# A change to a kernel

A Trainium2 kernel in Tile for eight cores. Each change is traced through the code before it is run; then its result is given, and at the end why.

## The inputs

From the reference program:

~~~python
kernel_name = 'mk_hybrid_d1_jaxref_r8_0e3858'
~~~

The reference program's inputs, by name, type and shape, before any split over the cores:

~~~text
L0_attn_a_hidden_states: bfloat16 [4, 1024, 128]
L0_attn_a_Wq: bfloat16 [128, 128]
L0_attn_a_bq: bfloat16 [128]
L0_attn_a_Wk: bfloat16 [128, 128]
L0_attn_a_bk: bfloat16 [128]
L0_attn_a_Wv: bfloat16 [128, 128]
L0_attn_a_bv: bfloat16 [128]
L0_attn_a_Wo: bfloat16 [128, 128]
L0_attn_a_bo: bfloat16 [128]
L0_attn_b_Wq: bfloat16 [128, 128]
L0_attn_b_bq: bfloat16 [128]
L0_attn_b_Wk: bfloat16 [128, 128]
L0_attn_b_bk: bfloat16 [128]
L0_attn_b_Wv: bfloat16 [128, 128]
L0_attn_b_bv: bfloat16 [128]
L0_attn_b_Wo: bfloat16 [128, 128]
L0_attn_b_bo: bfloat16 [128]
L0_ffn_gate_w: bfloat16 [32, 128]
L0_ffn_gate_bias: bfloat16 [32]
L0_ffn_expert_gate: bfloat16 [32, 64, 128]
L0_ffn_expert_up: bfloat16 [32, 64, 128]
L0_ffn_expert_down: bfloat16 [32, 128, 64]
L0_ffn_shared_gate: bfloat16 [128, 128]
L0_ffn_shared_up: bfloat16 [128, 128]
L0_ffn_shared_down: bfloat16 [128, 128]
~~~

## The kernel

This version passes the check below. Parts that the changes do not touch are left out, as marked.

~~~python
from contextlib import ExitStack
import numpy as np
import ml_dtypes
import concourse.bass as bass
import concourse.tile as tile
from concourse import mybir
from concourse.libnrt import (
    PhysicalAddress,
    get_dma_mask_from_physical,
    logical_to_physical_core_id,
)
from concourse.kernels.custom_comms.operand import DstId, remote_transfer
F32 = mybir.dt.float32
F32R = mybir.dt.float32r
BF16 = mybir.dt.bfloat16
F16 = mybir.dt.float16
I32 = mybir.dt.int32
ACT = mybir.ActivationFunctionType
ALU = mybir.AluOpType
AX = mybir.AxisListType
NC = 8
S, E = 1024, 128
OWN = 512
LH, RH = 25, 9
NK = LH + OWN + RH
QB = 86
NB = 6
SCALE = 8.0 ** -0.5
NEG = -1e30
SAFE = 60.0
def input_shard_spec():
    return {"L0_attn_a_hidden_states": (("core_a", "core_b"), None, None)}
def _block(b):
    nq = min(QB, OWN - QB * b)
    return nq, nq + LH + RH
# ... lines 36 to 48 left out
def _window_table():
    i = (np.arange(2)[:, None, None] * OWN + np.arange(OWN)[None, :, None])
    j = i - LH + np.arange(LH + RH + 1)[None, None, :]
    cs = i // 10 * 10
    ok = ((j >= cs) & (j < np.minimum(cs + 10, S))) | ((j >= i - 25) & (j < cs))
    ok &= (j >= 0) & (j < S)
    return np.where(ok, 0.0, NEG).reshape(2, 8, 64 * (LH + RH + 1)).astype(ml_dtypes.bfloat16)
def _const_f32():
    c = np.zeros((128, 148), np.float32)
    c[:, :128] = np.eye(128)
    for j in range(4):
        c[:, 128 + j] = (np.arange(128) // 8) % 4 == j
    c[:, 132:] = np.arange(128)[:, None] // 8 == np.arange(16)
    return c
def kernel(tc, ins, outs):
# ... lines 64 to 66 left out
    V, A, P, T = nc.vector, nc.scalar, nc.gpsimd, nc.tensor
# ... lines 68 to 73 left out
    with (
        nc.allow_low_precision(reason="fp16/bf16 operands with fp32 accumulation"),
        nc.allow_non_contiguous_dma(reason="small bias loads"),
        tc.tile_pool(name="const", bufs=1) as cp,
        tc.tile_pool(name="work", bufs=2) as wp,
        tc.tile_pool(name="big", bufs=1) as bp,
        tc.tile_pool(name="rot3", bufs=3) as rp,
        tc.tile_pool(name="epool", bufs=5) as ep,
        tc.tile_pool(name="dram", bufs=2, space=bass.MemoryType.DRAM) as dp,
        tc.tile_pool(name="ps_s", bufs=3, space=bass.MemoryType.PSUM) as pss,
        tc.tile_pool(name="ps_m", bufs=1, space=bass.MemoryType.PSUM) as psm,
        tc.tile_pool(name="ps_a", bufs=1, space=bass.MemoryType.PSUM) as psa,
        ExitStack() as ctx,
    ):
        xs = bp.tile([128, OWN], F16, name="xs")
        xr = bp.tile([128, OWN], F16, name="xr")
        gas = [bp.tile([128, 8, 2, E], BF16, name=f"ga{hx}") for hx in range(2)]
        ctx.enter_context(tc.manual_schedule())
        xo = cp.tile([128, 4, E], BF16, name="xo")
# ... lines 93 to 95 left out
        xh = cp.tile([LH + RH, E], BF16, name="xh")
        cf = cp.tile([128, 148], F32, name="cf")
# ... lines 98 to 101 left out
        nhalf = cp.tile([128, 8], F32, name="nhalf")
        V.memset(nhalf[:], -0.5)
        idb = cp.tile([128, 128], BF16, name="idb")
        hblk = cp.tile([128, 16], BF16, name="hblk")
        ones = cp.tile([16, 128], F32, name="ones")
        V.memset(ones[:], 1.0)
        consts = cp.tile([128, 2], F32, name="consts")
# ... lines 109 to 114 left out
        def load_w(eng, k):
            w = cp.tile([g(k).shape[0], 128], BF16, name=k + "_n")
            eng.dma_start(out=w[:], in_=g(k)[:, :])
            wn[k] = w
# ... lines 119 to 121 left out
        mk = cp.tile([128, NB, 128], BF16, name="mk")
# ... lines 123 to 125 left out
        bcol_b = cp.tile([128, 4], BF16, name="bcol_b")
        bcols = ("attn_a_bq", "attn_a_bv", "attn_b_bq", "attn_b_bk")
        nc.sync.dma_start(out=bcol_b[:, 0:1], in_=g(bcols[0])[:].unsqueeze(1))
        brow = cp.tile([128, 3, 128], BF16, name="brow")
        brows = ("attn_a_bo", "attn_b_bo", "attn_b_bv")
        dperm = dp.tile([16, 128, 2, 64], BF16, name="dperm")
# ... lines 132 to 134 left out
        egT = cp.tile([128, 16, 128], BF16, name="egT")
        nc.sync.dma_start_transpose(
            egT[:].rearrange("p e i -> p (e i)"), g("ffn_expert_gate").rearrange("e i h -> (e i) h"))
        euT = cp.tile([128, 16, 128], BF16, name="euT")
        nc.sync.dma_start_transpose(
            euT[:].rearrange("p e i -> p (e i)"), g("ffn_expert_up").rearrange("e i h -> (e i) h"))
        edT = cp.tile([128, 16, 128], BF16, name="edT")
        nc.sync.dma_start_transpose(
            edT[:].rearrange("p e h -> p (e h)"), dperm[:].rearrange("e h s i -> (e h) (s i)"))
        gb_b = cp.tile([128, 32], BF16, name="gb_b")
        def late_loads():
            nc.gpsimd.dma_start(out=bcol_b[:, 1:2], in_=g(bcols[1])[:].unsqueeze(1))
            nc.gpsimd.dma_start(out=brow[:, 0], in_=g(brows[0])[:].unsqueeze(0).to_broadcast([128, 128]))
            for i in range(2, 4):
                nc.gpsimd.dma_start(out=bcol_b[:, i:i + 1], in_=g(bcols[i])[:].unsqueeze(1))
            nc.gpsimd.dma_start(out=gb_b[:], in_=g("ffn_gate_bias")[:].unsqueeze(0).to_broadcast([128, 32]))
            for k in small[3:]:
                load_w(nc.sync, k)
            for i, k in list(enumerate(brows))[1:]:
                nc.sync.dma_start(out=brow[:, i], in_=g(k)[:].unsqueeze(0).to_broadcast([128, 128]))
        def transpose_w(keys, dts, copy=V.tensor_copy):
            pb = pss.tile([128, 2, 512], F32, name="s")[:, 0].bitcast(BF16)
            for i, k in enumerate(keys):
                n = g(k).shape[0]
                T.transpose(pb[:, 128 * i:128 * i + n], wn[k][:], idb[:n, :n])
            for i, (k, dt) in enumerate(zip(keys, dts)):
                n = g(k).shape[0]
                w = cp.tile([128, n], dt, name=k)
                copy(w[:], pb[:, 128 * i:128 * i + n])
                wT[k] = w
        def keep_warm(ps, n):
            for i in range(n):
                T.matmul(ps, lhsT=idb[:], rhs=idb[:].unsqueeze(1).to_broadcast([128, 4, 128]),
                         start=True, stop=True, skip_group_check=True)
        def ln_stats(src, n, t):
            st = wp.tile([128, 4, 6], F32, name="ln_st")
            mv = wp.tile([128, 4, 2], F32, name="ln_mv", bufs=4)
            for i in range(t):
                V.bn_stats(st[:n, i], src[:n, i])
            for i in range(t):
                V.bn_aggr(mv[:n, i], st[:n, i])
            rr = wp.tile([128, 4], F32, name="ln_rr", bufs=4)
            P.tensor_scalar(rr[:n, :t], mv[:n, :t, 1], 1e-5, 1.0, ALU.add, ALU.mult)
            P.tensor_tensor(rr[:n, :t], rr[:n, :t], nhalf[:n, :t], ALU.pow)
            return mv, rr
        def ln_apply(dst, src, n, t, mvrr):
            mv, rr = mvrr
            for i in range(t):
                V.tensor_scalar(dst[:n, i], src[:n, i], mv[:n, i, 0:1], rr[:n, i:i + 1],
                                ALU.subtract, ALU.mult)
        def safe_heads(sq_q, sq_k, bank):
# ... lines 186 to 189 left out
            mx = wp.tile([128, 2, 16], F32, name="sh_mx")
# ... lines 191 to 197 left out
            m2 = wp.tile([16, 2], F32, name="sh_m2")
            V.tensor_reduce(m2[:], ps[0:16, 0:256].rearrange("h (a t) -> h a t", a=2), axis=AX.X, op=ALU.max)
            ok = wp.tile([16, 1], F32, name="sh_ok")
# ... lines 201 to 204 left out
            bad = wp.tile([128, 1], I32, name="sh_bad")
            V.tensor_scalar(bad[:], ps[:, 0:1], 15.5, None, ALU.is_lt)
            yield bad
        def when(bad):
            v = P.value_load(bad[0:1, 0:1], min_val=0, max_val=1)
            for arm in tc.Switch({mybir.EngineType.Pool: v}, 2):
                if arm == 1:
                    yield
        def gexp(x):
            P.tensor_tensor(x, consts[:, 0:1].unsqueeze(2).to_broadcast(list(x.shape)), x, ALU.pow)
        def ginv(x):
            P.tensor_tensor(x, x, consts[:, 1:2].to_broadcast(list(x.shape)), ALU.pow)
# ... lines 217 to 229 left out
        def strided(a, *dims):
            return bass.AP(a.tensor, a.offset, [a.ap[0], *dims])
        def small_ps():
            return psm.tile([128, 512], F32, name="m")
        def slot_ps():
            return pss.tile([128, 2, 512], F32, name="s")[:, 0]
        def moe_pre(xin, hx, bank=small_ps, copy=V.tensor_copy):
# ... lines 237 to 239 left out
            xl = wp.tile([128, 2, E], F32, name="xl_m")
# ... lines 241 to 245 left out
            xT32 = wp.tile([128, 2, 256], F32, name="xT32")[:, 0]
            copy(xT32, ps[:, 0:256])
            xT16 = wp.tile([128, 256], F16, name="xT16")
            A.copy(xT16[:], ps[:, 0:256])
            yield "xT", xT16
            pl = slot_ps()
            for t in range(2):
                T.matmul(pl[:, 32 * t:32 * t + 32], lhsT=xT32[:, 128 * t:128 * t + 128], rhs=gw[:],
                         start=True, stop=True, skip_group_check=True)
            th = wp.tile([128, 2, 32], F32, name="th")
            A.activation(th[:].rearrange("p t e -> p (t e)"), pl[:, 0:64], ACT.Tanh, scale=0.5)
            yield "logits", None
            ch = wp.tile([128, 2, 32], F32, name="ch")
            V.scalar_tensor_tensor(out=ch[:], in0=th[:], scalar=0.5,
                                   in1=gbh[:].unsqueeze(1).to_broadcast([128, 2, 32]), op0=ALU.mult, op1=ALU.add)
            sco = wp.tile([128, 2, 32], F32, name="sco")
            P.tensor_scalar(sco[:], th[:], 0.5, 0.5, ALU.mult, ALU.add)
            gs = wp.tile([128, 2, 8], F32, name="gs")
            V.memset(gs[:], -3e38)
            mx = wp.tile([128, 2, 4, 8], F32, name="mx")
# ... lines 266 to 272 left out
            gm = wp.tile([128, 2, 8], F32, name="gm")
# ... lines 274 to 276 left out
            gsel = wp.tile([128, 2, 4], F32, name="gsel")
            V.tensor_tensor(gsel[:], gs[:, :, 0:4], gm[:, :, 1:2].to_broadcast([128, 2, 4]), ALU.is_ge)
            yield None, None
            mkd = wp.tile([128, 2, 32], F32, name="mkd")
# ... lines 281 to 285 left out
            m8 = wp.tile([128, 2, 8], F32, name="m8")
            rep = wp.tile([128, 2, 32], F32, name="rep")
# ... lines 288 to 293 left out
            wk = wp.tile([128, 2, 32], F32, name="wk")
            sm = wp.tile([128, 2], F32, name="sm")
# ... lines 296 to 305 left out
            yield "picked", None
            pw = slot_ps()
            for t in range(2):
                T.transpose(pw[0:32, 128 * t:128 * t + 128], wk[:, t], ident)
            yield "turned", None
            wTs = wp.tile([32, 256], F16, name="wTs")
            V.tensor_copy(wTs[:], pw[0:32, 0:256])
            yield "weights", wTs
        def until(gen, name, *fill):
            fill = list(fill)
            for at, r in gen:
                if at == name:
                    break
                if fill:
                    fill.pop(0)()
            for f in fill:
                f()
            return r
        def moe_hidden():
            hw = hw_tile()
            return hw[:, 0:17], hw[:, 17:33]
        def hw_tile():
            return wp.tile([128, 33, 256], F16, name="HW")
        def w_dma(wTs, wB):
            wd = dp.tile([32, 256], F16, name="wd")
            nc.sync.dma_start(out=wd[:], in_=wTs[:])
            for h in range(2):
                for s in range(2):
                    nc.sync.dma_start(
                        out=wB[64 * s:64 * s + 64, 8 * h:8 * h + 8],
                        in_=wd[16 * h:16 * h + 16].rearrange("(e s) t -> s e t", s=2)[s].unsqueeze(0)
                        .to_broadcast([64, 8, 256]))
        def slot_mm(xT16, pp, evac):
            sc = pss.tile([128, 2, 512], F32, name="s")
# ... lines 340 to 345 left out
            a = wp.tile([128, 512], F16, name="silu", bufs=9)
            A.activation(a[:, 0:256 * n], sc[:, 0, 0:256 * n], ACT.Silu)
            up = sc[:, 1, 0:256 * n]
            if evac:
                ub = wp.tile([128, 512], F16, name="up", bufs=9)
# ... lines 351 to 353 left out
        def slot_hu(H, pp, au, eng=V):
            hp = H[:, 2 * pp:2 * pp + au[0].shape[1] // 256].rearrange("p a b -> p (a b)")
            eng.tensor_tensor(hp, *au, ALU.mult)
        def moe_mul(eng, H, wB, pp):
            hp = H[:, 2 * pp:2 * pp + 2].rearrange("p a b -> p (a b)")
            eng.tensor_tensor(hp, hp, wB[:, 2 * pp:2 * pp + 2].rearrange("p a b -> p (a b)"), ALU.mult)
        def moe_down(H, acc, prs, last=True):
            for pr in prs:
                for t in range(2):
                    T.matmul(acc[:, 128 * t:128 * t + 128], lhsT=H[:, pr, 128 * t:128 * t + 128],
                             rhs=(edT[:, pr] if pr < 16 else sdT[:]),
                             start=(pr == 16 and t == 0), stop=(last and pr == 15), skip_group_check=True)
        def moe_out(dst, acc, src):
            V.tensor_tensor(dst[:].rearrange("p t e -> p (t e)"), acc[:, 0:256],
                            src.rearrange("p t e -> p (t e)"), ALU.add)
        def step(gen, n=1):
            for _ in range(n):
                r = next(gen, None)
            return r
        xlh = bp.tile([128, 1, E], F32, name="xl_h")
        xl = bp.tile([128, 4, E], F32, name="xl_a")
# ... lines 375 to 377 left out
        vp = bp.tile([128, 8, 4, 160], F16, name="vp")
# ... lines 379 to 381 left out
        bcol = cp.tile([128, 4], F32, name="bcol")
        bqs = cp.tile([128, 1], F32, name="bqs")
        gbh = cp.tile([128, 32], F32, name="gbh")
        V.tensor_copy(bcol[:, 0:1], bcol_b[:, 0:1])
        transpose_w(small[0:3], [F32R] * 3, A.copy)
        keep_warm(psa.tile([128, 512], F32, name="a")[:], 2)
        ln_apply(xl, xo, 128, 4, st)
        ln_apply(xlh, xh[:].unsqueeze(1), LH + RH, 1, sth)
        xT = bp.tile([128, NK], F32R, name="xT_a")
        pt = pss.tile([128, 2, 512], F32, name="s")
# ... lines 392 to 394 left out
        keep_warm(psa.tile([128, 512], F32, name="a")[:], 3)
# ... lines 396 to 400 left out
        qm = bp.tile([128, 4, OWN], F32R, name="qm_a")
        pq = pss.tile([128, 2, 512], F32, name="s")
        T.matmul(pq[:, 0], lhsT=wT["attn_a_Wq"][:], rhs=xT[:, LH:LH + OWN], start=True, stop=True)
        q32 = bp.tile([128, 4, E], F32, name="x3")[:].rearrange("p t e -> p (t e)")
# ... lines 405 to 408 left out
        kT = bp.tile([128, NK], F32R, name="kT_a")
        pk = pss.tile([128, 2, 512], F32, name="s")
# ... lines 411 to 414 left out
        sqk = wp.tile([128, NK], BF16, name="sq_b", bufs=3)
        keep_warm(psa.tile([128, 512], F32, name="a")[:], 3)
        A.activation(sqk[:], kT[:].bitcast(F32), ACT.Square)
        sqq = wp.tile([128, NK], BF16, name="sq_b", bufs=3)
        A.activation(sqq[:, 0:OWN], q32, ACT.Square)
        oT = bp.tile([128, OWN], F32R, name="oT_a")
        pes, os_ = {}, {}
        def a_qk(b):
            nq, nk = _block(b)
            q0 = QB * b
            pes[b] = wp.tile([128, 4, 4 * QB], F32R, name="pe")
            sc = [pss.tile([128, 2, 512], F32, name="s") for _ in range(2)]
            for j in range(4):
                for gg in range(4):
                    T.matmul(sc[gg // 2][:nk, gg % 2, j * nq:(j + 1) * nq],
                             lhsT=kT[32 * gg:32 * gg + 32, q0:q0 + nk],
                             rhs=qm[32 * gg:32 * gg + 32, j, q0:q0 + nq],
                             start=(j == 0), stop=False, skip_group_check=True)
            for gg in range(4):
                T.matmul(sc[gg // 2][:nk, gg % 2, 0:4 * nq], lhsT=mk[:, b, 0:nk],
                         rhs=idb[:, 0:nq].unsqueeze(1).to_broadcast([128, 4, nq]),
                         start=False, stop=True, skip_group_check=True)
            for gp in range(2):
                A.activation(pes[b][:nk, 2 * gp:2 * gp + 2, 0:4 * nq], sc[gp][:nk, :, 0:4 * nq], ACT.Exp)
        def a_pv(b, acc=None):
            nq, nk = _block(b)
            if acc is None:
                acc = psa.tile([128, 512], F32, name="a")
            for h in range(16):
                hw = min(16, h + 8)
                T.matmul(acc[:nq, h * 10:hw * 10],
                         lhsT=pes[b][:nk, h // 4, (h % 4) * nq:(h % 4 + 1) * nq],
                         rhs=vb[:nk, b, h:hw, :].rearrange("p h d -> p (h d)"),
                         start=True, stop=True, skip_group_check=True)
            av = acc[:nq, 0:160].rearrange("p (h d) -> p h d", d=10)
            rc = wp.tile([128, 16, 1], F32, name="rc")
            V.reciprocal(rc[:nq], av[:, :, 8:9])
            os_[b] = wp.tile([128, 16, 8], F32, name="o_a")
            V.tensor_tensor(os_[b][:nq], av[:, :, 0:8], rc[:nq].to_broadcast([nq, 16, 8]), ALU.mult)
        def a_tr(b):
            nq, nk = _block(b)
            pt = psm.tile([128, 512], F32, name="m")
            T.transpose(pt[:, 0:nq], os_[b][:nq].rearrange("p h d -> p (h d)"), ident[:nq, :nq])
            V.tensor_scalar(oT[:, QB * b:QB * b + nq], pt[:, 0:nq], bcol[:, 1:2], None, ALU.add)
        def a_exact(bad):
            NW, CK = LH + RH + 1, 64 + LH + RH
            for _ in when(bad):
                qd = dp.tile([128, OWN], F32, name="ax_qd", bufs=1)
                kd = dp.tile([128, NK], F32, name="ax_kd", bufs=1)
                vd = dp.tile([NK, 128], F32, name="ax_vd", bufs=1)
                od = dp.tile([128, OWN], F32, name="ax_od", bufs=1)
# ... lines 466 to 493 left out
                    def qw(d):
                        return qa[:, 64 * d + i0:64 * d + i0 + 32].unsqueeze(2).to_broadcast([128, 32, NW])
                    def kw(d):
                        return strided(ka[:, CK * d + i0:], (1, 32), (1, NW))
# ... lines 498 to 512 left out
                    for d in range(8):
                        P.tensor_tensor(tm, sc, strided(va[:, 8 * i0 + d:], (8, 32), (8, NW)), ALU.mult)
                        fold(tm, NW)
                        P.tensor_copy(oa[:, d, i0:i0 + 32].unsqueeze(2), tm[:, :, 0:1])
                for h in range(16):
                    p = slice(8 * h, 8 * h + 8)
                    P.dma_start(out=od[p].rearrange("d (c i) -> c d i", c=8), in_=oa[p])
                P.dma_start(out=oX[:].bitcast(F32), in_=od[:])
                P.tensor_tensor(oX[:], oX[:].bitcast(F32), bcol[:, 1:2].to_broadcast([128, OWN]), ALU.add)
        x1 = bp.tile([128, 4, E], F32, name="x1")
        oX = bp.tile([128, OWN], F32R, name="x2")
        P.memset(oX[:].bitcast(F32), 0.0)
        def a_wo(hx):
            c = slice(256 * hx, 256 * hx + 256)
            V.copy_predicated(oT[:, c], bad[:].to_broadcast([128, 256]), oX[:, c])
            ps = psm.tile([128, 512], F32, name="m")
            for t in range(2):
                lhsT = oT[:].rearrange("f (h p t) -> f h t p", h=2, t=2)[:, hx, t]
                T.matmul(ps[:, 128 * t:128 * t + 128], lhsT=lhsT, rhs=wT["attn_a_Wo"][:],
                         start=True, stop=True, skip_group_check=True)
            V.tensor_tensor(x1[:, 2 * hx:2 * hx + 2].rearrange("p t e -> p (t e)"), ps[:, 0:256],
                            xb[:, 2 * hx:2 * hx + 2].rearrange("p t e -> p (t e)"), ALU.add)
        a_qk(0)
        vb = bp.tile([128, NB, 16, 10], F32R, name="vb_a")
        on = cp.tile([128, NB, 16, 2], F32, name="ones_a")
        V.memset(on[:].rearrange("p b h d -> p (b h d)"), 1.0)
        V.tensor_copy(vb[:, :, :, 8:10], on[:])
        pv = pss.tile([128, 2, 512], F32, name="s")
        for b in range(NB):
            nq, nk = _block(b)
            T.matmul(pv[:nk, b // 4, 128 * (b % 4):128 * (b % 4) + 128], lhsT=xT[:, QB * b:QB * b + nk],
                     rhs=wT["attn_a_Wv"][:], start=True, stop=True, skip_group_check=True)
        for b0, b1, i in ((0, 4, 0), (4, 5, 1), (5, 6, 1)):
            nk = _block(b0)[1]
            c0 = 128 * (b0 % 4)
            V.tensor_copy(vb[:nk, b0:b1, :, 0:8].rearrange("p b h d -> p (b h) d"),
                          pv[:nk, i, c0:c0 + 128 * (b1 - b0)].rearrange("p (h d) -> p h d", d=8))
        a_qk(1)
        sh = safe_heads([sqq[:, 128 * i:128 * i + 128] for i in range(4)],
                        [sqk[:, c:c + 128] for c in (0, 128, 256, 384, NK - 128)], small_ps)
        step(sh)
        a_pv(0)
        step(sh)
        xb = bp.tile([128, 4, E], F32, name="xb")
        P.tensor_tensor(xb[:], xo[:], brow[:, 0:1].to_broadcast([128, 4, 128]), ALU.add)
        for b in range(2, NB):
            a_qk(b)
            if b == 2:
                V.tensor_copy(bcol[:, 1:4], bcol_b[:, 1:4])
                V.tensor_scalar(bqs[:], bcol[:, 2:3], SCALE, None, ALU.mult)
                V.tensor_scalar(gbh[:], gb_b[:], 0.5, None, ALU.add)
            a_tr(b - 2)
            if b == 5:
                until(p0, "xl")
            a_pv(b - 1)
            if b == 3:
                transpose_w(small[4:], [F32] + [BF16] * 6 + [F32R])
                sgT, suT, sdT, gw = (wT["ffn_" + k] for k in ("shared_gate", "shared_up", "shared_down", "gate_w"))
            if b == 2:
                bad = step(sh)
                a_exact(bad)
            if b == 4:
                transpose_w(small[3:4], [F32R])
                keep_warm(pss.tile([128, 2, 512], F32, name="s")[:, 0], 4)
                a_wo(0)
                p0 = moe_pre(x1, 0)
                until(p0, "stats")
        xT0 = until(p0, "xT")
        a_pv(NB - 1, slot_ps())
        a_tr(NB - 2)
        until(p0, "logits")
        m0 = {8: slot_mm(xT0, 8, True)}
        until(p0, "scores")
        a_tr(NB - 1)
        m0[0] = slot_mm(xT0, 0, True)
        a_wo(1)
        cc = ctx.enter_context(tc.collective(
            replica_groups=[list(range(NC))], sems=3, shared_outs=[xr[:], gas[0][:], gas[1][:]]))
        x2 = bp.tile([128, 4, E], F32, name="x2")
        x2b = bp.tile([128, 4, E], F32, name="x2b")
        qb = bp.tile([128, 4, OWN], F32, name="qm_a")[:, 0:2].rearrange("p a b -> p (a b)").bitcast(F16)
        qb = qb.rearrange("p (j t) -> p j t", j=4)
        kb = bp.tile([128, NK], F32, name="kT_a")[:, 0:512].bitcast(F16).rearrange("p (s t) -> p s t", s=2)
        qs16 = bp.tile([128, OWN], F16, name="qs_b")
        def b_v(si, t0, n, ps):
            V.tensor_tensor(
                vp[:, 4 * si + t0:4 * si + t0 + n].rearrange("p t g (j c) -> p t (g j) c", c=40)[:, :, :, 0:8],
                ps.rearrange("p (t h d) -> p t h d", t=n, d=8),
                brow[:, 2].rearrange("p (h d) -> p h d", d=8).unsqueeze(1).to_broadcast([128, n, 16, 8]), ALU.add)
        def b_own(hx, bank):
            c = slice(256 * hx, 256 * hx + 256)
            st = ln_stats(x2[:, 2 * hx:2 * hx + 2], 128, 2)
            P.tensor_tensor(x2b[:, 2 * hx:2 * hx + 2], x2[:, 2 * hx:2 * hx + 2],
                            brow[:, 1:2].to_broadcast([128, 2, 128]), ALU.add)
            yield
            xl = wp.tile([128, 2, E], F32, name="xl_m")
            ln_apply(xl, x2[:, 2 * hx:2 * hx + 2], 128, 2, st)
            yield
            ps = bank()
            for t in range(2):
                T.transpose(ps[:, 128 * t:128 * t + 128], xl[:, t], ident)
            V.tensor_copy(xs[:, c], ps[:, 0:256])
            yield
            ps = pss.tile([128, 2, 512], F32, name="s")
            T.matmul(ps[:, 1, 0:256], lhsT=wT["attn_b_Wk"][:], rhs=xs[:, c], start=True, stop=True, skip_group_check=True)
            T.matmul(ps[:, 0, 0:256], lhsT=wT["attn_b_Wq"][:], rhs=xs[:, c], start=True, stop=True, skip_group_check=True)
            for t in range(2):
                T.matmul(ps[:, 0, 256 + 128 * t:384 + 128 * t], lhsT=xs[:, c][:, 128 * t:128 * t + 128],
                         rhs=wT["attn_b_Wv"][:], start=True, stop=True, skip_group_check=True)
            q16 = qs16[:, c]
            for i in (0, 1) if hx == 0 else (1, 0):
                if i == 0:
                    A.activation(q16, ps[:, 0, 0:256], ACT.Identity, bias=bqs[:], scale=SCALE)
                else:
                    A.activation(kb[:, 0, c], ps[:, 1, 0:256], ACT.Identity, bias=bcol[:, 3:4])
            for j in range(4):
                V.tensor_scalar(qb[:, j, c], q16, hms[:, j:j + 1], None, ALU.mult)
            yield
            b_v(0, 2 * hx, 2, ps[:, 0, 256:512])
            yield
        def moe_both(p0, p1, h0, xT0, m0, x, dst, after0):
            h1 = moe_hidden()
            late = len(m0) > 4
            m1, done = {}, {0, 1} if late else set()
            def a0(*pps):
                for pp in pps:
                    if pp not in m0:
                        m0[pp] = slot_mm(xT0, pp, True)
            def b0(*pps, eng=V):
                for pp in pps:
                    if pp not in done:
                        done.add(pp)
                        slot_hu(h0[0], pp, m0[pp], eng)
            def a1(*pps):
                for pp in pps:
                    m1[pp] = slot_mm(xT1, pp, True)
            def b1(*pps):
                for pp in pps:
                    if ("b", pp) not in done:
                        done.add(("b", pp))
                        slot_hu(h1[0], pp, m1[pp])
            acc = psa.tile([128, 512], F32, name="a")
            if late:
                a0(7)
                until(p0, "turned")
                until(p1, "xl")
                w_dma(until(p0, "weights"), h0[1])
                b0(8)
                xT1 = until(p1, "xT")
                b0(2, eng=P)
                b0(3, 4)
                until(p1, "logits")
                a1(8)
                until(p1, "scores")
                a1(0)
                until(p1, "groups")
                a1(1, 2, 3)
                until(p1, "picked")
            else:
                a0(1, 2, 3, 4, 5)
                until(p0, "turned")
                until(p1, "xl")
                w_dma(until(p0, "weights"), h0[1])
                xT1 = until(p1, "xT")
                b0(0, 1, eng=P)
                b0(8)
                a0(6)
                until(p1, "logits")
                a0(7)
                until(p1, "scores")
                b0(2, 3, eng=P)
                for i in (0, 1):
                    moe_mul(P, *h0, i)
                until(p1, "groups", lambda: b0(4), lambda: b0(5), lambda: b0(6))
                moe_mul(V, *h0, 2)
                moe_mul(V, *h0, 3)
                b0(7)
                a1(8, 0, 1, 2, 3, 4)
                for i in range(4, 8):
                    moe_mul(V, *h0, i)
                until(p1, "chosen")
                moe_down(h0[0], acc, (16, 4, 5, 6, 7, 0, 1, 8, 9, 10, 11, 2, 3, 12, 13, 14, 15))
                a1(5)
                moe_out(dst[0], acc, x[:, 0:2])
                step(after0)
                until(p1, "picked")
            w_dma(until(p1, "weights"), h1[1])
            if late:
                for i in range(4):
                    moe_mul(P, *h0, i)
                b0(5, 6, 7)
                a1(4)
                for i in range(4, 8):
                    moe_mul(V, *h0, i)
                a1(5, 6, 7)
                moe_down(h0[0], acc, (16, 0, 1, 2, 3, 8, 9, 10, 11, 4, 5, 6, 7, 12, 13, 14, 15))
                b1(8, 0, 1, 2, 3, 4, 5)
                moe_out(dst[0], acc, x[:, 0:2])
                step(after0)
                b1(6, 7)
                for i in (2, 3):
                    moe_mul(P, *h1, i)
                for i in (0, 1):
                    moe_mul(V, *h1, i)
                acc = psa.tile([128, 512], F32, name="a")
                moe_down(h1[0], acc, (16, 0, 1, 2, 3), last=False)
                for i in range(4, 8):
                    moe_mul(V, *h1, i)
                keep_warm(slot_ps(), 5)
                moe_down(h1[0], acc, range(4, 16))
            else:
                a1(6, 7)
                step(after0)
                b1(8, 0, 1)
                step(after0)
                b1(2, 3)
                step(after0)
                b1(4, 5)
                for i in range(2):
                    moe_mul(P, *h1, i)
                step(after0)
                step(after0)
                for i in (2, 3):
                    moe_mul(V, *h1, i)
                b1(6, 7)
                for i in range(4, 8):
                    moe_mul(V, *h1, i)
                acc = psa.tile([128, 512], F32, name="a")
                moe_down(h1[0], acc, (16, 4, 5, 6, 7, 0, 1, 8, 9, 10, 11, 2, 3, 12, 13, 14, 15))
                step(after0)
            moe_out(dst[1], acc, x[:, 2:4])
        o0, o1 = b_own(0, small_ps), b_own(1, lambda: psa.tile([128, 512], F32, name="a"))
        def send():
            for arm in tc.SwitchCoreId([mybir.EngineType.Pool], n=256):
                dst = logical_to_physical_core_id(arm.logical ^ 1, arm.node_id_4, trn_type="TRN2")
                pa = PhysicalAddress.from_phys(dst)
                mask = get_dma_mask_from_physical(arm.pa.phys, dst)
                cc.remote_dma_fused([remote_transfer(
                    dst_ids=[DstId(rid=pa.rid, pnc=pa.pnc)], dma_engine_mask=mask,
                    remote_sem=cc.sems[0].sem, src=xs[:], dst=xr[:])])
                cc.wait_inc(cc.sems[0], bin(mask).count("1"), acquire=[xr[:]])
        def kv_partner():
            ps = pss.tile([128, 2, 512], F32, name="s")
            T.matmul(ps[:, 0], lhsT=wT["attn_b_Wk"][:], rhs=xr[:], start=True, stop=True)
            for t in range(4):
                T.matmul(ps[:, 1, 128 * t:128 * t + 128], lhsT=xr[:, 128 * t:128 * t + 128],
                         rhs=wT["attn_b_Wv"][:], start=True, stop=True, skip_group_check=True)
            A.activation(kb[:, 1], ps[:, 0], ACT.Identity, bias=bcol[:, 3:4])
            b_v(1, 0, 4, ps[:, 1])
        units = [(qh, kt) for qh in range(2) for kt in range(8)]
        NU = len(units)
        es, dns, rcps, pns, oaccs = {}, {}, {}, {}, {}
        x3 = bp.tile([128, 4, E], F32, name="x3")
        def b_scores(qh, kt, p):
            si, t = kt // 4, kt % 4
            sc = [pss.tile([128, 2, 512], F32, name="s") for _ in range(2)]
            for jx in range(2):
                for gg in range(4):
                    T.matmul(sc[gg // 2][:, gg % 2, 256 * jx:256 * jx + 256],
                             lhsT=kb[32 * gg:32 * gg + 32, si, 128 * t:128 * t + 128],
                             rhs=qb[32 * gg:32 * gg + 32, 2 * p + jx, 256 * qh:256 * qh + 256],
                             start=True, stop=True, skip_group_check=True)
            return sc
        def b_pv(acc, pn, kt):
            for j in range(4):
                for gg in range(4):
                    T.matmul(acc[32 * gg:32 * gg + 32, 0:256],
                             lhsT=vp[:, kt, gg, 32 * j:32 * j + 32], rhs=pn[:, j // 2, gg // 2, gg % 2, j % 2],
                             start=(kt == 0 and j == 0), stop=(kt == 7 and j == 3), skip_group_check=True)
        def b_exact(bad):
            for _ in when(bad):
                qd = dp.tile([128, OWN], F16, name="bx_qd", bufs=1)
                kd = dp.tile([32, 128, 32], F16, name="bx_kd", bufs=1)
                vd = dp.tile([S, 128], F16, name="bx_vd", bufs=1)
                od = dp.tile([128, OWN], F32, name="bx_od", bufs=1)
                P.dma_start(out=qd[:], in_=qs16[:])
                for si in range(2):
                    P.dma_start(out=kd[16 * si:16 * si + 16].rearrange("c f j -> f c j"),
                                in_=kb[:, si].rearrange("f (c j) -> f c j", j=32))
                for t in range(8):
                    P.dma_start(out=vd[128 * t:128 * t + 128].rearrange("k (h d) -> k h d", d=8),
                                in_=vp[:, t].rearrange("k g (j c) -> k (g j) c", c=40)[:, :, 0:8])
                qt = wp.tile([128, 4, 128], F16, name="silu", bufs=9)
                o = bp.tile([128, 4, E], F32, name="xb")
                P.memset(o[:], 0.0)
                for f in range(0, 128, 16):
                    for t in range(4):
                        P.dma_start(out=qt[:, t, f:f + 16],
                                    in_=qd[f:f + 16, 128 * t:128 * t + 128].rearrange("f q -> q f"))
                pa, pb = (hw_tile()[:].rearrange("p a b -> p (a b)") for _ in range(2))
                pr, kc, vc = pa[:, 0:8192].bitcast(F32), pb[:, 0:4096], pb[:, 4096:8192]
                sc = wp.tile([128, 4, 4 * QB], F32R, name="pe")[:].rearrange("p a b -> p (a b)").bitcast(F32)[:, 0:1024]
                sj = sc.rearrange("p (t j h) -> p t j h", t=2, h=16)
                sc = sc.rearrange("p (t h j) -> p t h j", t=2, h=16)
                tm2 = pa[:, 8192:8320].bitcast(F32).rearrange("p (t o j) -> p t o j", t=2, o=1)
                p_fj = pr.rearrange("p (f j) -> p f j", f=128)
                p_jf = pr.rearrange("p (j f) -> p j f", j=32)
                tm, t1, t2 = (pr[:, a:b].rearrange("p (t h j) -> p t h j", t=2, j=32)
                              for a, b in ((0, 1024), (1024, 1536), (1536, 2048)))
                by_h = "p t h j -> p t j h"
                for c in range(32):
                    P.dma_start(out=kc.rearrange("p (f j) -> p f j", j=32),
                                in_=kd[c].unsqueeze(0).to_broadcast([128, 128, 32]))
                    P.dma_start(out=vc, in_=vd[32 * c:32 * c + 32].rearrange("j f -> (j f)").unsqueeze(0)
                                .to_broadcast([128, 4096]))
                    for t0 in (0, 2):
                        for t in range(2):
                            P.tensor_tensor(p_fj, kc.rearrange("p (f j) -> p f j", j=32),
                                            qt[:, t0 + t].unsqueeze(2).to_broadcast([128, 128, 32]), ALU.mult)
                            p_d = p_fj.rearrange("p (h d) j -> p h j d", d=8)
                            fold(p_d, 8)
                            P.tensor_copy(sc[:, t].unsqueeze(3), p_d[:, :, :, 0:1])
                        P.tensor_copy(tm, sc)
                        fold(tm.rearrange(by_h), 16, tmp=(t1.rearrange(by_h), t2.rearrange(by_h)))
                        P.tensor_tensor(sc, sc, tm[:, :, 0:1].to_broadcast([128, 2, 16, 32]), ALU.subtract)
                        gexp(sc.rearrange("p t h j -> p (t h) j"))
                        P.tensor_copy(tm, sc)
                        fold(tm.rearrange(by_h), 16)
                        ginv(tm[:, :, 0])
                        P.tensor_copy(tm2, tm[:, :, 0:1])
                        P.tensor_tensor(tm, sc, tm2.to_broadcast([128, 2, 16, 32]), ALU.mult)
                        P.tensor_copy(sj.rearrange("p t j h -> p t h j"), tm)
                        for t in range(2):
                            for j in range(0, 32, 8):
                                P.tensor_tensor(
                                    p_jf[:, j:j + 8].rearrange("p j (h d) -> p (j h) d", d=8),
                                    vc[:, 128 * j:128 * j + 1024].rearrange("p (x d) -> p x d", d=8),
                                    sj[:, t, j:j + 8].rearrange("p j h -> p (j h)").unsqueeze(2)
                                    .to_broadcast([128, 128, 8]), ALU.mult)
                            fold(p_jf.rearrange("p j f -> p f j"), 32)
                            P.tensor_tensor(o[:, t0 + t], o[:, t0 + t], p_jf[:, 0], ALU.add)
                for f in range(0, 128, 16):
                    for t in range(4):
                        P.dma_start(out=od[f:f + 16, 128 * t:128 * t + 128].rearrange("f q -> q f"),
                                    in_=o[:, t, f:f + 16])
                P.dma_start(out=obX[:].bitcast(F32), in_=od[:])
                P.tensor_copy(obX[:], obX[:].bitcast(F32))
        def qk(m):
            qh, kt = units[m // 2]
            p = m % 2
            if p == 0:
                es[m // 2] = ep.tile([128, 2, 2, 2, 2, 256], BF16, name="e")
            sc = b_scores(qh, kt, p)
            for gp in range(2):
                A.activation(es[m // 2][:, p, gp].rearrange("p i j q -> p i (j q)"), sc[gp][:], ACT.Exp)
        def den(m):
            n, p = m // 2, m % 2
            if p == 0:
                dns[n] = dbank[:, 256 * (n % 2):256 * (n % 2) + 256]
            for i in range(8):
                gp, gi, jx = i // 4, i // 2 % 2, i % 2
                T.matmul(dns[n], lhsT=idb[:], rhs=es[n][:, p, gp, gi, jx],
                         start=(p == 0 and i == 0), stop=(p == 1 and i == 7))
            if p == 1:
                rcp = rp.tile([128, 256], BF16, name="rcp")
                dsb = rp.tile([128, 256], F32, name="dsb")
                V.tensor_copy(dsb[:], dns[n])
                V.reciprocal(rcp[:], dsb[:])
                rcps[n] = rcp
        def norm(n):
            pns[n] = es[n][:].bitcast(F16)
            rcp = rcps[n]
            dst = pns[n][:].rearrange("p a b i j q -> p (a b i j) q")
            src = es[n][:].rearrange("p a b i j q -> p (a b i j) q")
            for eng, lo, hi in {SWITCH_UNIT: ((V, 0, 8), (V, 8, 16)),
                                NU - 2: ((P, 12, 16), (V, 0, 4), (V, 4, 8), (V, 8, 12)),
                                NU - 1: ((P, 12, 16), (V, 0, 4), (V, 4, 8), (V, 8, 12))}.get(n, ((V, 0, 9), (P, 9, 16))):
                eng.tensor_tensor(dst[:, lo:hi], src[:, lo:hi],
                                  rcp[:].unsqueeze(1).to_broadcast([128, hi - lo, 256]), ALU.mult)
        def pv(n):
            qh, kt = units[n]
            if kt == 0:
                oaccs[qh] = psa.tile([128, 512], F32, name="a")
            b_pv(oaccs[qh], pns[n], kt)
            if kt == 7:
                obs[qh] = wp.tile([128, 256], F32R, name="ob")
                V.tensor_copy(obs[qh][:], oaccs[qh][:, 0:256])
        obs = {}
        def pick(qh):
            V.copy_predicated(obs[qh][:], bad[:].to_broadcast([128, 256]), obX[:, 256 * qh:256 * qh + 256])
        def wo(qh):
            ps = slot_ps()
            for t in range(2):
                T.matmul(ps[:, 128 * t:128 * t + 128], lhsT=obs[qh][:, 128 * t:128 * t + 128],
                         rhs=wT["attn_b_Wo"][:], start=True, stop=True, skip_group_check=True)
            V.tensor_tensor(x3[:, 2 * qh:2 * qh + 2].rearrange("p t e -> p (t e)"), ps[:, 0:256],
                            x2b[:, 2 * qh:2 * qh + 2].rearrange("p t e -> p (t e)"), ALU.add)
        SWITCH_UNIT = 8
        sqs = []
        def square(eng, src):
            sq = wp.tile([128, NK], BF16, name="sq_b", bufs=3)
            if eng is A:
                A.activation(sq[:, 0:OWN], src, ACT.Square)
            else:
                eng.tensor_tensor(sq[:, 0:OWN], src, src, ALU.mult)
            sqs.append([sq[:, 128 * i:128 * i + 128] for i in range(4)])
        warm = cp.tile([128, 1], F32, name="warm")
        def after1():
            for i in range(4):
                if i == 3:
                    A.activation(warm[:], consts[:, 1:2], ACT.Exp)
                step(o0)
                yield
            qk(0)
            step(o0)
            yield
            qk(1)
            yield
            qk(2)
            yield
        p1 = moe_pre(x1, 1)
        until(p1, "stats")
        until(p0, "groups")
        moe_both(p0, p1, moe_hidden(), xT0, m0, x1, (x2[:, 0:2], x2[:, 2:4]), after1())
        obX = bp.tile([128, OWN], F32R, name="oT_a")
        dbank = psm.tile([128, 512], F32, name="m")
        for m in range(2 * NU):
            if m == 0:
                step(o1)
            if m == 7:
                kv_partner()
            if m == 28:
                until(p0, "xl")
            if m >= 30:
                den(m - 1)
                if m == 30:
                    norm(NU - 2)
            if 1 < m < 2 * NU - 1:
                qk(m + 1)
            if m in (1, 2):
                step(o1)
            if m == 2:
                step(o1)
                send()
                den(1)
                norm(0)
                step(o1)
            if m == 2:
                square(P, qs16[:])
                square(P, kb[:, 0])
            if m == 31:
                m0 = {8: slot_mm(xT0, 8, True)}
                den(31)
            if m % 2 == 1 and m >= 7:
                pv(m // 2 - 3)
            if m >= 1 and m not in (2, 30, 31):
                den(m - 1)
                if m % 2 == 0:
                    norm(m // 2 - 1)
            if m == 7:
                P.memset(obX[:].bitcast(F32), 0.0)
            if m == 8:
                square(A, kb[:, 1])
            if m == 11:
                sh = safe_heads(sqs[0], sqs[1] + sqs[2], slot_ps)
            if m in (11, 13, 15):
                bad = step(sh)
            if m == 2 * SWITCH_UNIT + 2:
                b_exact(bad)
            if m == 21:
                pick(0)
            if m == 24:
                wo(0)
                p0 = moe_pre(x3, 0, lambda: bank0[0](), A.copy)
            if m == 25:
                until(p0, "stats")
            if m == 30:
                bank0 = [slot_ps]
                xT0 = until(p0, "xT")
                bank0[0] = small_ps
        m0[0] = slot_mm(xT0, 0, True)
        norm(NU - 1)
        until(p0, "logits")
        pv(NU - 3)
        for i in (1, 2):
            m0[i] = slot_mm(xT0, i, True)
        pv(NU - 2)
        for i in (3, 4):
            m0[i] = slot_mm(xT0, i, True)
        until(p0, "scores")
        pv(NU - 1)
        m0[5] = slot_mm(xT0, 5, True)
        pick(1)
        until(p0, "groups")
        wo(1)
        m0[6] = slot_mm(xT0, 6, True)
        p1 = moe_pre(x3, 1)
        until(p1, "stats")
        until(p0, "chosen")
        hid = moe_hidden()
        for i in range(2):
            slot_hu(hid[0], i, m0[i], P)
        ov = out.rearrange("b (c h p t) e -> p (b c) h (t e)", c=2, h=2, t=2)
        ys = [bp.tile([128, 2, E], BF16, name=f"y{hx}") for hx in range(2)]
        def gather(hx):
            return cc.remote_dma_broadcast_einops(gas[hx][:], ys[hx][:], remote_sem=cc.sems[1 + hx],
                                                  repeat="R p t e -> S p R t e")
        def store(hx, inc):
            cc.wait_inc(cc.sems[1 + hx], inc, acquire=[gas[hx][:]])
            nc.sync.dma_start(out=ov[:, :, hx], in_=gas[hx][:].rearrange("p r t e -> p r (t e)"))
        def after():
            incs.append(gather(0))
            yield
        incs = []
        moe_both(p0, p1, hid, xT0, m0, x3, ys, after())
        incs.append(gather(1))
        store(0, incs[0])
        store(1, incs[1])
~~~

## The check

Each version is built for the chip and then run in the instruction-level simulator with its race detector on. The run must end, and the outputs must be finite and agree with the reference within bounds. A version can fail by a data race, a semaphore race, a deadlock, NaN or inf, wrong values, a read of memory that it has not written, or a refusal by the build. The simulator fills memory that was never written with NaN and refuses most reads of bytes that still belong to an earlier tile. Tile gives a tile its slot at its first write; tiles of one tag take their slots in the order in which the code first writes them, while other ready work may be reordered; a deadlock over slots is found when the kernel is built.

## Change 1, to the kernel above

~~~diff
--- before.py
+++ after.py
@@ -710,16 +710,16 @@
                 moe_out(dst[0], acc, x[:, 0:2])
                 step(after0)
                 b1(6, 7)
-                for i in (2, 3):
-                    moe_mul(P, *h1, i)
-                for i in (0, 1):
+                moe_mul(P, *h1, 2)
+                for i in (0, 1, 3):
                     moe_mul(V, *h1, i)
                 acc = psa.tile([128, 512], F32, name="a")
-                moe_down(h1[0], acc, (16, 0, 1, 2, 3), last=False)
+                moe_down(h1[0], acc, (16,), last=False)
+                keep_warm(slot_ps(), 3)
+                moe_down(h1[0], acc, (0, 1, 2, 3), last=False)
                 for i in range(4, 8):
                     moe_mul(V, *h1, i)
-                keep_warm(slot_ps(), 5)
-                moe_down(h1[0], acc, range(4, 16))
+                moe_down(h1[0], acc, (6, 7, 4, 5, *range(8, 16)))
             else:
                 a1(6, 7)
                 step(after0)
@@ -738,7 +738,9 @@
                 for i in range(4, 8):
                     moe_mul(V, *h1, i)
                 acc = psa.tile([128, 512], F32, name="a")
-                moe_down(h1[0], acc, (16, 4, 5, 6, 7, 0, 1, 8, 9, 10, 11, 2, 3, 12, 13, 14, 15))
+                moe_down(h1[0], acc, (16, 4, 5, 6, 7, 0, 1), last=False)
+                keep_warm(small_ps(), 3)
+                moe_down(h1[0], acc, (8, 9, 10, 11, 2, 3, 12, 13, 14, 15))
                 step(after0)
             moe_out(dst[1], acc, x[:, 2:4])
         o0, o1 = b_own(0, small_ps), b_own(1, lambda: psa.tile([128, 512], F32, name="a"))
@@ -913,9 +915,11 @@
                     A.activation(warm[:], consts[:, 1:2], ACT.Exp)
                 step(o0)
                 yield
+            keep_warm(psa.tile([128, 512], F32, name="a")[:], 3)
             qk(0)
             step(o0)
             yield
+            keep_warm(psa.tile([128, 512], F32, name="a")[:], 2)
             qk(1)
             yield
             qk(2)
~~~

### Trace

1. The diff, in order.
   - Late branch, multiplies: H1 pair 3 moves from P to V. P keeps pair 2, and V has 0, 1, 3. Only `HW` tiles are touched.
   - Late branch, down projection: `moe_down` is split into (16), (0..3), (6,7,4,5,8..15). The `keep_warm(slot_ps(), 5)` is removed, and `keep_warm(slot_ps(), 3)` is put after the first piece. It touches psa tag "a" and pss tag "s".
   - Else branch: `moe_down` is split into seven and ten indices, with `keep_warm(small_ps(), 3)` between them, on psm tag "m".
   - `after1`: `keep_warm` of 3 before `qk(0)` and of 2 before `qk(1)`, each on a new psa "a" tile.
   - No semaphore is named anywhere.

2. Which branch runs when? `late = len(m0) > 4`. In the first MoE `m0` holds 8 and 0, length 2, so the else branch runs. In the second it holds 8,0,1,2,3,4,5,6, length 8, so the late branch runs. Each edited branch runs once.

3. Late multiplies. `moe_mul(eng, H, wB, pp)` covers H[2pp] and H[2pp+1].
   - P with pp=2 writes H 4,5. V with 0, 1, 3 writes H 0..3 and 6,7. The later loop, 4..7, writes 8..15.
   - Every index 0..15 is multiplied once, and 16 is the shared expert, left unscaled as before.
   - Each is preceded by `slot_hu` from `b1(8, 0, ..., 5)` and `b1(6, 7)`. For pp=3, `b1` filled H 6,7 on V, and the same engine now multiplies in place. Tile tracks that read-after-write through the tile.
   - Both operands of the V form are fp16 in SBUF, starting at partition 0, so the quadrant hang condition is not met.

4. Late down projection: does each `lhsT` read come after its scaling in the text?
   - (16) needs `b1(8)`, which is earlier. (0,1,2,3) needs pairs 0,1, which are earlier. 6,7 needs pair 3 on V, and 4,5 needs pair 2 on P; both are above. 8..15 need the loop 4..7, above the last call.
   - The count is 1+4+12 = 17, with no repeat and no gap.

5. Flags in the late branch. `start=(pr == 16 and t == 0)` is true on the first matmul only. It clears the bank's bits. t=1 of pr 16 finds clear bits on columns 128..255 and overwrites. All others add.
   - `stop=(last and pr == 15)` fires in the last call, which ends at 15.
   - Could the `keep_warm` in between, with `start=True`, wipe the partial sum? The Trainium skill's PSUM page bounds a `first_mm` clear to the 2 KiB bank of its own output. `slot_ps()` is a pss tile, and `acc` is a psa tile. Both are live, so the banks are disjoint and the partial sum survives.

6. PSUM space and the pss slot. pss has 3 slots × 2 banks = 6, psm 1, psa 1, total 8 of 8. No pool grows.
   - The slot for the late `keep_warm` is free once `slot_mm(..., True)` results have been moved to "silu" and "up" SBUF tiles. Part of `slot_mm` is left out, but `evac` and the printed `ub` tile show that form. All a1 calls precede it, so PE waits only on A or V work placed earlier.

7. Else branch split. The first call has 16,4,5,6,7,0,1 with `last=False`. The second has 8,9,10,11,2,3,12,13,14,15. That is 7+10 = 17 distinct indices, in the old order. Start fires once at 16, and stop fires at 15 of the second call, whose default is `last=True`. `moe_out(dst[1], acc, ...)` follows both.

8. Is psm "m" free there? It has one slot.
   - Its earlier holders are `a_wo(1)`, read by V; `p1`'s bank, copied to `xT32` and `xT16`; and then `o0`'s third step, `ps = bank()`, whose transposes are read by `V.tensor_copy(xs[:, c], ps[:, 0:256])`.
   - `step(after0)` calls before the second `acc` number 6: one after `moe_out(dst[0])`, then after a1(6,7), after b1(8,0,1), after b1(2,3), and two after the P multiplies. The third one carries the copy to `xs`, so it lies ahead of the keep-warm.
   - The next holder is `dbank`, taken after `moe_both` and first written at `den`. The keep-warm tile has no reader, so it ends with its own writes. No cycle forms, and the bits it leaves are cleared by `den`'s `start`, since `p == 0 and i == 0` sets it.

9. psa "a" in `after1`. Yields 1 to 4 are the i loop. Step 5 writes keep-warm and `qk(0)`, and step 6 writes keep-warm and `qk(1)`.
   - First writes of "a" run: acc for h0 (`moe_down`), keep-warm (step 5), keep-warm (step 6), acc for h1.
   - The h0 acc is last read in `moe_out(dst[0], ...)`, before step 1, so its slot is released first. Step 7, which stands between `moe_down` of h1 and `moe_out(dst[1])`, is `qk(2)` and asks for no "a" tile. Had the keep-warm sat at step 7, it would have needed the slot of the unread acc. It does not.
   - After that come o1's bank and `oaccs[0]`, both later than `moe_out(dst[1])`.

10. Operands of the new calls. Inside `keep_warm`, `T.matmul(ps, ...)` writes 4×128 = 512 fp32 columns, one bank.
    - `psa.tile(...)[:]` and `slot_ps()`, which ends in `[:, 0]`, are access patterns. `small_ps()` returns `psm.tile([128, 512], F32, name="m")` with no index, so the bare tile reaches `matmul`.
    - Every printed call indexes its tile first; `keep_warm` receives `[:]` or `[:, 0]` elsewhere. The shape is right, and whether the builder turns a bare tile into its whole access pattern is not shown. The Trainium skill does not say. This stays open; a refusal would be at build time.

11. Reads of unwritten bytes: `idb` has been used by `keep_warm` since early on. Nothing reads the new tiles. ACT, DMA and remote traffic are unchanged, so no semaphore count moves.

12. Weighing. Values, groups, slots and orders all close. The riskiest new access is the keep-warm writes to psa "a" between two accumulators. They are closed by `moe_out(dst[0], acc, x[:, 0:2])` standing before the first `step(after0)`, and by step 7 being `qk(2)`. The one open point is the unindexed tile of `small_ps()`, which could only fail as a build refusal. The forecast leans to a pass, with that refusal as the alternative.

Verdict before the run: it passes the check (chance of passing: 64 in 100).

### Result

The version passed the check.

## Why change 1 passed

A near version deadlocked:

~~~text
concourse.bass_interp.DeadlockException: Deadlock detected!
Tile a_1497 (needed by I-1498, InstMatmult from kernel.py::167) is waiting for a slot of tag 'a' (without tag= or offset=, a tile's tag is its name) of pool 'ps_a' (bufs=1); all of that tag's slots are held by a_1482.
If the tiles on a line above must be live at the same time, raise bufs= for their tag or give some of them another tag.
Core 0, ins I-1499, InstMatmult from kernel.py::167 deadlocked waiting for instruction I-1498, InstMatmult from kernel.py::167 to start in instruction I-1499
[cut]
~~~

From that version to this one:

~~~diff
--- before.py
+++ after.py
@@ -711,14 +711,14 @@
                 step(after0)
                 b1(6, 7)
-                for i in (2, 3):
-                    moe_mul(P, *h1, i)
-                for i in (0, 1):
+                moe_mul(P, *h1, 2)
+                for i in (0, 1, 3):
                     moe_mul(V, *h1, i)
                 acc = psa.tile([128, 512], F32, name="a")
-                moe_down(h1[0], acc, (16, 0, 1, 2, 3), last=False)
+                moe_down(h1[0], acc, (16,), last=False)
+                keep_warm(slot_ps(), 3)
+                moe_down(h1[0], acc, (0, 1, 2, 3), last=False)
                 for i in range(4, 8):
                     moe_mul(V, *h1, i)
-                keep_warm(slot_ps(), 5)
-                moe_down(h1[0], acc, range(4, 16))
+                moe_down(h1[0], acc, (6, 7, 4, 5, *range(8, 16)))
             else:
                 a1(6, 7)
@@ -740,5 +740,5 @@
                 acc = psa.tile([128, 512], F32, name="a")
                 moe_down(h1[0], acc, (16, 4, 5, 6, 7, 0, 1), last=False)
-                keep_warm(psa.tile([128, 512], F32, name="a")[:], 3)
+                keep_warm(small_ps(), 3)
                 moe_down(h1[0], acc, (8, 9, 10, 11, 2, 3, 12, 13, 14, 15))
                 step(after0)
~~~

The easiest place to break is the else branch, where the warm-up matmuls stand inside an open accumulation. `acc` comes from `ps_a` with `bufs=1`, and it is freed only after `moe_out(dst[1], acc, x[:, 2:4])`. That read needs the second `moe_down`, which is written after the warm-up.

The near version wrote `keep_warm(psa.tile([128, 512], F32, name="a")[:], 3)` there. Its first matmul needs the only "a" slot, and the matmuls that would finish `acc` stand behind it on the TensorE queue. The message fits: a_1497, needed by I-1498, waits for tag 'a' held by a_1482, and I-1499 waits for I-1498. The message gives only the shared matmul line in `keep_warm`, but its numbers identify the tiles: between a_1482 and a_1497 lie 14 numbers, the 7 indices × 2 matmuls of the first `moe_down`, so a_1482 is `acc` and a_1497 the warm-up tile. The late-branch lines that also differ change no tile of tag "a". The slot rule is Tile's, as the message states it.

`keep_warm(small_ps(), 3)` takes "m" of `ps_m` instead. Its previous holder, `o0`'s bank, is last read by `V.tensor_copy(xs[:, c], ps[:, 0:256])` in the third `step(after0)`, before the second `acc` is taken. The warm-up's `start=True` clears only its own bank, by the Trainium skill's PSUM page, so the partial sum survives.

The two "a" tiles in `after1` are written in steps 5 and 6, after `moe_out(dst[0], ...)` and before the second `acc`.

The trace in hindsight. The forecast was right. Step 8 decided it by tracing the "m" slot to the copy into `xs`; step 9 supplied the rule that a warm-up tile on "a" would need "the slot of the unread acc".

One clause is too wide: step 11's "no semaphore count moves" holds for the DMA and remote counts but not for those of TensorE, P and V, because Tile generates the engines' semaphores itself and the change adds matmuls and moves a multiply from P to V. Recounted: 6 `step(after0)` calls before the second `acc`, 7+10 and 1+4+12 = 17 indices, 8 of 8 banks.

Step 6 leaned on the partly omitted `slot_mm`, and step 8's account of `p1`'s bank on the partly omitted `moe_pre`. The pass settles step 10's open doubt: the builder accepts the unindexed tile from `small_ps()` as a matmul output. It settles nothing about timing or behaviour on the chip, which was not run.

To carry over. When warm-up matmuls are put inside an open accumulation, check that their PSUM tile does not use the accumulator's single-slot tag, and that the last reader of the tag used instead is written earlier.
